# A change to a kernel

A Trainium2 kernel in raw Bass. Each change is traced through the code before it is run; then its result is given, and at the end why.

## The inputs

The reference program's inputs, by name, type and shape:

~~~text
x: float32 [12500, 128]
src: int32 [200000]
dst: int32 [200000]
edge_attr_64: float32 [200000, 64]
edge_weight: float32 [200000]
L0_gnn_weight: float32 [128, 128]
L0_gnn_weight_edge: float32 [64, 128]
L0_gnn_bias: float32 [128]
L1_gnn_W: float32 [128, 128]
L1_gnn_b: float32 [128]
~~~

## The kernel

This version passes the check below. Parts that the changes do not touch are left out, as marked.

~~~python
import concourse.bass as bass
from concourse import mybir
from contextlib import ExitStack
def gnn_two_layers(nc, x, src, dst, edge_attr, edge_w, w0, w0_edge, b0, w1, b1, out, h_tab, g_tab):
    f32 = mybir.dt.float32
    i32 = mybir.dt.int32
    ALU = mybir.AluOpType
    ACT = mybir.ActivationFunctionType
    AX = mybir.AxisListType
    P = 128
    N, D = x.shape
    E = src.shape[0]
    DE = edge_attr.shape[1]
    K = 4
    CH = K * P
    NC = E // CH
    TAIL = E - NC * CH
    TP = TAIL // K
    assert TP * K == TAIL and 0 < TP < P
    NCH = NC + 1
    U = 6
# ... lines 22 to 37 stand in the diff
    ctx = ExitStack()
    with ctx:
        def sb(name, shape, dt=f32):
            return ctx.enter_context(nc.sbuf_tensor(name, shape, dt))
        def sem(name):
            return ctx.enter_context(nc.semaphore(name))
        agg = sb("agg", [P, 2, NP])
        xs = sb("xs", [P, NB, D])
        dst_tab = sb("dst_tab", [P, K, TW])
        src_tab = sb("src_tab", [P, K, TW])
        w_tab = sb("w_tab", [P, K, TW])
# ... lines 49 to 83 stand in the diff
        rows_si = agg[:, 1, RL:2 * RL].bitcast(i32).rearrange("p (g e) -> p g e", g=5)
        rows_d = agg[:, 1, 2 * RL:3 * RL].rearrange("p (g e) -> p g e", g=5)
# ... lines 86 to 100 stand in the diff
        consts_in = sem("consts_in")
        ident_ok = sem("ident_ok")
        iota_ok = sem("iota_ok")
        pads_ok = sem("pads_ok")
# ... lines 105 to 111 stand in the diff
        var_ok = sem("var_ok")
        sqrt_ok = sem("sqrt_ok")
        affine_ok = sem("affine_ok")
        h_ready = sem("h_ready")
        h_out = sem("h_out")
        agg_zero = sem("agg_zero")
        we_t = sem("we_t")
        we_tc = sem("we_tc")
        wew_t = sem("wew_t")
        wew_ok = sem("wew_ok")
# ... lines 122 to 124 left out
        class Layer:
            def __init__(self, n):
                self.idx_ready = sem(f"idx_ready{n}")
                self.opened = sem(f"opened{n}")
                self.got = [sem(f"got{n}_{u}") for u in range(U)]
                self.s_ready = sem(f"s_ready{n}")
                self.win_ready = sem(f"win_ready{n}")
                self.added = sem(f"added{n}")
                self.xrel_ok = sem(f"xrel_ok{n}")
                self.sx_ready = sem(f"sx_ready{n}")
# ... lines 135 to 152 stand in the diff
        out_ok = sem("out_ok")
        out_done = sem("out_done")
        block = ctx.enter_context(nc.Block())
        def loop(eng, n, body, first=1):
            for i in range(first):
                body(i)
            with eng.Fori(first, n) as i:
                body(i)
# ... lines 161 to 166 stand in the diff
        gg = g_tab.rearrange("(b p) d -> p b d", p=P)
        @block.sync
        def _(sp):
            sp.wait_ge(rows_zero, 3)
            for i, (rows, a) in enumerate(((rows_si, src), (rows_di, dst), (rows_w, edge_w))):
                sp.dma_start(rows[:, 0:RG, :], a[0:RG * P * CH].rearrange("(g c e) -> c g e", g=RG, c=P)
                             ).then_inc(rows_in, 16)
                sp.dma_start(rows[0:RR, RG, :], a[RG * P * CH:NC * CH].rearrange("(c e) -> c e", c=RR)
                             ).then_inc(rows_in, 16)
                sp.dma_start(rows[0:1, RG + 1, 0:TAIL], a[NC * CH:E].rearrange("(c e) -> c e", c=1)
# ... lines 177 to 195 stand in the diff
                             .rearrange("(p k) d -> p (k d)", k=K)).then_inc(ef_in[u % EF], 16)
            loop(sp, IT, lambda i: [ef_load(i * U + u, u) for u in range(U)])
# ... lines 198 to 217 stand in the diff
        def _(pool):
            pool.memset(xs[:, NB - 1, :], 0.0).then_inc(x_zero, 1)
            for rows in (rows_si, rows_di, rows_w):
                pool.memset(rows[:, RG:RG + 2, :], 0).then_inc(rows_zero, 1)
            pool.memset(ident[:, :], 0.0).then_inc(ident_ok, 1)
# ... lines 223 to 233 stand in the diff
                pool.sem_inc(L.opened, 1)
                for k in range(K):
                    pool.indirect_dma_start(
# ... lines 237 to 269 stand in the diff
                               ACT.Copy).then_inc(L.idx_ready, 1)
            def step(L, i, u):
                c = i * U + u
                if L is L0:
                    ge(act, L0.added, 2 * (c - EF + 1))
                    act.wait_ge(ef_in[u % EF], 16 * (i * (U // EF) + u // EF + 1))
                    act.activation(es[:, u % EF, :, 0:DE], ef[:, u % EF, :].rearrange("p (k d) -> p k d", k=K),
                                   ACT.Copy).then_inc(es_ready, 1)
                    act.activation(es[:, u % EF, :, DE + 1:DX], w_tab[:, :, bass.ds(c, 1)], ACT.Copy
                                   ).then_inc(es_ready, 1)
                before = u + LEAD - U
                if before >= 0:
                    act.wait_ge(L.got[before], 16 * K * (i + 1))
                elif not (isinstance(i, int) and i == 0):
                    act.wait_ge(L.got[before + U], 16 * K * i)
                stage_idx(L, c + LEAD, u + LEAD)
            def tail_cols():
                act.wait_ge(L0.added, 2 * (NC - EF + 1))
                act.wait_ge(ef_in[0], 16 * (IT * (U // EF) + 1))
                act.activation(es[0:TP, 0, :, 0:DE], ef[0:TP, 0, :].rearrange("p (k d) -> p k d", k=K),
# ... lines 290 to 335 stand in the diff
            def link(ins):
# ... lines 337 to 392 stand in the diff
            start = dve.alloc_register("window_start")
            startx = dve.alloc_register("extra_window_start")
            def one_hot(L, dest, rel):
                for k in range(K):
                    d, w = rel(k)
                    if L is L0:
                        last = nc.vector.tensor_scalar(dest[:, k, :], iota, d, None, ALU.is_equal)
# ... lines 400 to 402 left out
            def add_window(L, at, ps, s):
                ops = [(D, 0)] if L is L1 else [(D, 0), (DX, 1)]
                for rows, plane in ops:
                    w = agg[0:rows, plane, bass.ds(at, P)]
                    nc.vector.tensor_tensor(w, w, ps[0:rows, plane * P:(plane + 1) * P], ALU.add).then_inc(s, 1)
            def build(L, c, u):
                ge(dve, L.win_ready, c - 1)
                col = bass.ds(c, 1)
                one_hot(L, S[:, u % 2], lambda k: (dst_tab[:, k, col], w_tab[:, k, col])).then_inc(L.s_ready, 1)
            def finish(L, c, u, packed_c):
# ... lines 413 to 418 left out
                with dve.If(n > 0):
# ... lines 420 to 423 left out
                    with dve.Fori(0, n):
                        dve.wait_ge(L.xrel_ok, dve.snap(writes, min_val=1))
# ... lines 426 to 430 left out
                        dve.wait_ge(L.xrel_ok, dve.snap(writes, min_val=1))
                        one_hot(L, SX, lambda k: (xrel[:, k:k + 1], w_tab[:, k, col])).then_inc(L.sx_ready, 1)
                        dve.wait_ge(L.winx_ready, dve.snap(extras, min_val=1))
                        add_window(L, dve.snap(startx, min_val=0, max_val=N - 1), winx, L.addedx)
                with dve.Else():
# ... lines 436 to 444 stand in the diff
                    build(L, i * U, 0)
                    for u in range(U):
# ... lines 447 to 525 stand in the diff
                last = nc.tensor.transpose(gt[0][0:1, place[g]:place[g] + n], packed[0:n, g:g + 1],
                                           ident[0:n, 0:n])
            last.then_inc(meta_t, 1)
# ... lines 529 to 544 stand in the diff
                    last = mm(ps[:, 0:P], ring[0:rows, slot, k * D:(k + 1) * D], tiles[0:rows, k, :],
                              start=(k == 0), stop=(k == K - 1))
                if L is L0:
                    for k in range(K):
                        last = mm(ps[0:DX, P:2 * P], es[0:rows, ti, k, :], tiles[0:rows, k, :],
                                  start=(k == 0), stop=(k == K - 1))
                last.then_inc(s, 1)
            def chunk(L, c, u, rows, fills, val):
                n = val & (P - 1)
                pe.wait_ge(L.got[u], 16 * K * fills)
# ... lines 555 to 559 left out
                with pe.If(n > 0):
                    with pe.Fori(0, n):
                        pe.reg_add(extras, extras, 1)
                        pe.wait_ge(L.sx_ready, pe.snap(extras, min_val=1))
# ... lines 564 to 610 stand in the diff
    import numpy as _np
    import concourse.bacc as _bacc
    from concourse import mybir as _mybir
    from concourse.bass_utils import run_bass_kernel_spmd as _run
# ... lines 615 to 628 left out
~~~

## The check

Each version is built for the chip and then run in the instruction-level simulator with its race detector on. The run must end, and the outputs must be finite and agree with the reference within bounds. A version can fail by a data race, a semaphore race, a deadlock, NaN or inf, wrong values, a read of memory that it has not written, or a refusal by the build. The simulator fills memory that was never written with NaN and refuses most reads of bytes that still belong to an earlier tile.

## Change 1, to the kernel above

~~~diff
--- before.py
+++ after.py
@@ -22,16 +22,21 @@
     IT = NC // U
     assert IT * U == NC
     EF = 3
-    LEAD = 4
+    LEAD = 5
     TW = NCH + LEAD - 1
     DX = DE + 2
     NB = -(-N // P)
     NT = N - (NB - 1) * P
     NP = (NB + 1) * P
-    G = 14
+    G = 7
     NG = NB // G
     assert NG * G == NB
-    H = G // 2
+    G4 = 4
+    B = 2 * G
+    NBT = NB // B
+    NM = IT + 1
+    PAD = 64
+    assert all((t * 147) >> 10 == t // G for t in range(NB + 1))
     RG = NC // P
     RR = NC - RG * P
     EPS = 1e-5
@@ -49,35 +54,42 @@
         ring = sb("ring", [P, U, K * D])
         ef = sb("ef", [P, EF, K * DE])
         es = sb("es", [P, EF, K, DX])
-        S = sb("S", [P, 2, K, P])
-        SX = sb("SX", [P, K, P])
+        SS = sb("SS", [P, 3, K, P])
+        S = SS[:, 0:2]
+        SX = SS[:, 2]
         xrel = sb("xrel", [P, K])
         idx = sb("idx", [P, U, K], i32)
         meta = sb("meta", [1, NCH], i32)
         ident = sb("ident", [P, P])
-        iota_i = sb("iota_i", [P, P], i32)
         w0_sb = sb("w0_sb", [P, D])
         w1_sb = sb("w1_sb", [P, D])
-        we_sb = sb("we_sb", [DE, D])
-        weT = sb("weT", [P, DE])
         wew = sb("wew", [P, D])
         b0_sb = sb("b0_sb", [P, D])
         b1_sb = sb("b1_sb", [P, D])
-        stage = sb("stage", [P, 2, 2, P])
-        tbuf = sb("tbuf", [P, 2, D])
-        stats = sb("stats", [P, NB, 6])
-        deg_rows = sb("deg_rows", [NB, 2, P])
-        mn = sb("mn", [P, 5])
-        mx = sb("mx", [P, 5])
-        span = sb("span", [P, 5], i32)
-        extra = sb("extra", [P, 5], i32)
-        packed = sb("packed", [P, 5])
-        v = sb("v", [P, 2, NB])
-        r = sb("r", [P, 2, NB])
-        q = sb("q", [P, 2, NB])
-        norms = sb("norms", [P, 2, NB])
-        scale = sb("scale", [P, NB])
-        shift = sb("shift", [P, NB])
+        pick = sb("pick", [P, 2])
+        stage = sb("stage", [P, G, 2, P])
+        gbuf = sb("gbuf", [P, G, D])
+        stats = sb("stats", [P, G, 6])
+        v = sb("v", [P, 2, G])
+        r = sb("r", [P, 2, G])
+        q = sb("q", [P, 2, G])
+        scale = sb("scale", [P, G])
+        shift = sb("shift", [P, G])
+        dinv = sb("dinv", [P, NB])
+        final = sb("final", [1, NM], i32)
+        pre = SS[:, :, :, :].rearrange("p a k n -> p (a k n)")
+        mn, mx, packed = pre[:, 0:5], pre[:, 5:10], pre[:, 10:15]
+        span, extra = pre[:, 15:20].bitcast(i32), pre[:, 20:25].bitcast(i32)
+        iota_i = pre[:, P:2 * P].bitcast(i32)
+        we_sb = pre[0:DE, 2 * P:3 * P]
+        weT = pre[:, 3 * P:3 * P + DE]
+        rowm = pre[0:1, 512:512 + NCH]
+        least = [pre[0:1, 1024:1024 + NM + PAD], pre[0:1, 1024 + NM + PAD:1024 + 2 * (NM + PAD)]]
+        group_i = pre[0:1, 1300:1300 + NM].bitcast(i32)
+        group_s = pre[0:1, 1366:1366 + NM].bitcast(i32)
+        ln = stage[:, :, :, :].rearrange("p g a n -> p (g a n)")
+        stats0 = ln[:, 0:6 * NB].rearrange("p (b s) -> p b s", s=6)
+        v0, r0, q0, u0, scale0, shift0 = (ln[:, (6 + n) * NB:(7 + n) * NB] for n in range(6))
         RL = 5 * CH
         assert 4 * RL <= NP and RL <= U * K * D
         rows_di = agg[:, 1, 0:RL].bitcast(i32).rearrange("p (g e) -> p g e", g=5)
@@ -86,15 +98,16 @@
         rows_s = agg[:, 1, 3 * RL:4 * RL].rearrange("p (g e) -> p g e", g=5)
         rows_w = ring[:, :, :].rearrange("p u e -> p (u e)")[:, 0:RL].rearrange("p (g e) -> p g e", g=5)
         hbuf = agg[:, 0, 0:NB * P].rearrange("p (b d) -> p b d", d=D)
-        gbuf = ring[:, :, :].rearrange("p u e -> p (u e)")[:, 0:G * D].rearrange("p (b d) -> p b d", d=D)
         bank = [ctx.enter_context(nc.psum_tensor(f"bank{i}", [P, 512], f32)) for i in range(8)]
         iota = bank[7][:, 0:P]
         win = [bank[0], bank[1]]
         winx = bank[2]
         tr = [bank[3], bank[4]]
-        zb = [bank[3], bank[4]]
         gt = [bank[5], bank[6]]
-        x_in = [sem(f"x_in{g}") for g in range(NG)]
+        def z(j):
+            return bank[3 + j // G4][:, (j % G4) * D:(j % G4 + 1) * D]
+        degs = bank[4][:, (G - G4) * D:(G - G4) * D + 2 * G].rearrange("p (g j) -> p g j", j=2)
+        x_in = [sem(f"x_in{g}") for g in range(NBT)]
         rows_zero = sem("rows_zero")
         x_zero = sem("x_zero")
         rows_in = sem("rows_in")
@@ -105,7 +118,6 @@
         iota_ps = sem("iota_ps")
         rows_f = sem("rows_f")
         meta_t = sem("meta_t")
-        meta_ok = sem("meta_ok")
         tab_t = sem("tab_t")
         tab_ok = sem("tab_ok")
         dchain = sem("dchain")
@@ -135,18 +147,26 @@
                 self.winx_ready = sem(f"winx_ready{n}")
                 self.addedx = sem(f"addedx{n}")
         L0, L1 = Layer(0), Layer(1)
-        deg_moved = sem("deg_moved")
+        rows_s_ok = sem("rows_s_ok")
+        rows_d_ok = sem("rows_d_ok")
+        mn_ok = sem("mn_ok")
+        st_ok = sem("st_ok")
+        final_ok = sem("final_ok")
+        pick_ok = sem("pick_ok")
+        staged = sem("staged")
         deg_t = sem("deg_t")
-        norms_ok = sem("norms_ok")
-        staged = sem("staged")
+        gvar_ok = sem("gvar_ok")
+        gsqrt_ok = sem("gsqrt_ok")
         z_ready = sem("z_ready")
         t_ok = sem("t_ok")
         x1_ok = sem("x1_ok")
-        st_ok = sem("st_ok")
+        gst_ok = sem("gst_ok")
+        gchain = sem("gchain")
+        gaffine_ok = sem("gaffine_ok")
         g_ready = sem("g_ready")
-        g_out = [sem("g_out0"), sem("g_out1")]
+        g_out = sem("g_out")
         g_t = sem("g_t")
-        g_seed = sem("g_seed")
+        seeded = sem("seeded")
         staged1 = sem("staged1")
         z1_ready = sem("z1_ready")
         t1_ok = sem("t1_ok")
@@ -161,6 +181,16 @@
         def ge(eng, s, val):
             if not (isinstance(val, int) and val <= 0):
                 eng.wait_ge(s, val)
+        def node_groups(eng, i, grp, work):
+            if isinstance(i, int) and i == 0:
+                return
+            n = eng.value_load(final[0:1, bass.ds(i, 1)], min_val=0, max_val=NG)
+            with eng.If(n > 0):
+                with eng.Fori(0, n):
+                    work()
+                    eng.reg_add(grp, grp, 1)
+            with eng.Else():
+                pass
         xg = x[0:(NB - 1) * P, :].rearrange("(b p) d -> p b d", p=P)
         og = out[0:(NB - 1) * P, :].rearrange("(b p) d -> p b d", p=P)
         hg = h_tab.rearrange("(b p) d -> p b d", p=P)
@@ -177,19 +207,19 @@
                              ).then_inc(rows_in, 16)
                 sp.dma_start(rows[0:1, RG + 1, TAIL:CH], a[E - CH + TAIL:E].rearrange("(c e) -> c e", c=1)
                              ).then_inc(rows_in, 16)
-            for g in range(NG):
-                lo, hi = g * G, min((g + 1) * G, NB - 1)
+            for g in range(NBT):
+                lo, hi = g * B, min((g + 1) * B, NB - 1)
                 sp.dma_start(xs[:, lo:hi, :], xg[:, lo:hi, :]).then_inc(x_in[g], 16)
             sp.wait_ge(x_zero, 1)
-            sp.dma_start(xs[0:NT, NB - 1, :], x[(NB - 1) * P:N, :]).then_inc(x_in[NG - 1], 16)
+            sp.dma_start(xs[0:NT, NB - 1, :], x[(NB - 1) * P:N, :]).then_inc(x_in[NBT - 1], 16)
             sp.dma_start(w0_sb[:, :], w0).then_inc(consts_in, 16)
             sp.dma_start(w1_sb[:, :], w1).then_inc(consts_in, 16)
-            sp.dma_start(we_sb[:, :], w0_edge).then_inc(consts_in, 16)
+            sp.dma_start(we_sb, w0_edge).then_inc(consts_in, 16)
             sp.dma_start(b0_sb[:, :], b0.partition_broadcast(P)).then_inc(consts_in, 16)
             sp.dma_start(b1_sb[:, :], b1.partition_broadcast(P)).then_inc(consts_in, 16)
-            for g in range(NG):
-                sp.wait_ge(h_ready, (g + 1) * G)
-                sp.dma_start(hg[:, g * G:(g + 1) * G, :], hbuf[:, g * G:(g + 1) * G, :]).then_inc(h_out, 16)
+            for g in range(NBT):
+                sp.wait_ge(h_ready, (g + 1) * B)
+                sp.dma_start(hg[:, g * B:(g + 1) * B, :], hbuf[:, g * B:(g + 1) * B, :]).then_inc(h_out, 16)
             def ef_load(c, u):
                 ge(sp, es_ready, 2 * (c - EF + 1))
                 sp.dma_start(ef[:, u % EF, :], edge_attr[bass.ds(c * CH, CH), :]
@@ -198,20 +228,11 @@
             sp.wait_ge(es_ready, 2 * (NC - EF + 1))
             sp.dma_start(ef[0:TP, 0, :], edge_attr[NC * CH:E, :].rearrange("(p k) d -> p (k d)", k=K)
                          ).then_inc(ef_in[0], 16)
-            sp.wait_ge(L0.added, 2 * NCH)
-            for j in range(2):
-                sp.dma_start(deg_rows[:, j, :], agg[DE + j:DE + j + 1, 1, 0:NB * P]
-                             .rearrange("o (b n) -> o b n", b=NB)).then_inc(deg_moved, 16)
-            def g_store(i):
-                for j in range(2):
-                    sp.wait_ge(g_ready, i * G + (j + 1) * H)
-                    sp.dma_start(gg[:, bass.ds(i * G + j * H, H), :], gbuf[:, j * H:(j + 1) * H, :]
-                                 ).then_inc(g_out[j], 16)
-            loop(sp, NG, g_store)
-            for g in range(NG):
-                lo, hi = g * G, min((g + 1) * G, NB - 1)
+            with sp.Fori(0, NG - 1) as g:
                 sp.wait_ge(out_ok, (g + 1) * G)
-                sp.dma_start(og[:, lo:hi, :], xs[:, lo:hi, :]).then_inc(out_done, 16)
+                sp.dma_start(og[:, bass.ds(g * G, G), :], xs[:, bass.ds(g * G, G), :]).then_inc(out_done, 16)
+            sp.wait_ge(out_ok, NB)
+            sp.dma_start(og[:, NB - G:NB - 1, :], xs[:, NB - G:NB - 1, :]).then_inc(out_done, 16)
             sp.dma_start(out[(NB - 1) * P:N, :], xs[0:NT, NB - 1, :]).then_inc(out_done, 16)
             sp.wait_ge(out_done, (NG + 1) * 16)
         @block.gpsimd
@@ -223,11 +244,21 @@
             pool.wait_ge(ident_ok, 1)
             pool.affine_select(out=ident[:, :], in_=ident[:, :], compare_op=ALU.not_equal, fill=1.0,
                                base=0, pattern=[[-1, P]], channel_multiplier=1).then_inc(ident_ok, 1)
-            pool.iota(iota_i[:, :], pattern=[[1, P]], base=0, channel_multiplier=0).then_inc(iota_ok, 1)
+            pool.iota(iota_i, pattern=[[1, P]], base=0, channel_multiplier=0).then_inc(iota_ok, 1)
             pool.memset(es[:, :, :, :], 1.0).then_inc(es_ones, 1)
             for tab in (dst_tab, src_tab, w_tab):
                 pool.memset(tab[:, :, NCH:TW], 0.0).then_inc(pads_ok, 1)
             pool.memset(wew[:, :], 0.0).then_inc(pads_ok, 1)
+            pool.memset(pick[:, :], 0.0).then_inc(pick_ok, 1)
+            pool.wait_ge(pick_ok, 1)
+            pool.affine_select(out=pick[:, :], in_=pick[:, :], compare_op=ALU.not_equal, fill=1.0,
+                               base=-DE, pattern=[[-1, 2]], channel_multiplier=1).then_inc(pick_ok, 1)
+            pool.wait_ge(mn_ok, 1)
+            for g in range(5):
+                pool.tensor_scalar(rows_d[:, g, :], rows_d[:, g, :], mn[:, g:g + 1], None, ALU.subtract
+                                   ).then_inc(rows_d_ok, 1)
+            pool.wait_ge(tab_t, 3 * K)
+            pool.memset(agg[:, 1, :], 0.0).then_inc(agg_zero, 1)
             def gathers(L, table, c, u, rows, added):
                 pool.wait_ge(L.idx_ready, c + 1)
                 ge(pool, L.added, added * (c - U + 1))
@@ -237,33 +268,35 @@
                         ring[0:rows, u, k * D:(k + 1) * D], None, table[:, :],
                         bass.IndirectOffsetOnAxis(ap=idx[0:rows, u, k:k + 1], axis=0),
                     ).then_inc(L.got[u], 16)
-            for L, table, done, added in ((L0, h_tab, [(h_out, 16 * NG)], 2),
-                                          (L1, g_tab, [(g_out[0], 16 * NG), (g_out[1], 16 * NG)], 1)):
+            for L, table, done, added in ((L0, h_tab, [(h_out, 16 * NBT)], 2),
+                                          (L1, g_tab, [(g_out, 16 * NG)], 1)):
                 for s, n in done:
                     pool.wait_ge(s, n)
-                if L is L1:
-                    pool.wait_ge(g_t, 2 * NG)
                 loop(pool, IT, lambda i: [gathers(L, table, i * U + u, u, P, added) for u in range(U)])
                 gathers(L, table, NC, 0, TP, added)
         @block.scalar
         def _(act):
+            def norm_rows(g):
+                act.wait_ge(affine_ok, g + 1)
+                with act.Fori(g * B, (g + 1) * B) as b:
+                    act.activation(hbuf[:, bass.ds(b, 1), :], xs[:, bass.ds(b, 1), :], ACT.Relu,
+                                   bias=shift0[:, bass.ds(b, 1)], scale=scale0[:, bass.ds(b, 1)]
+                                   ).then_inc(h_ready, 1)
             act.wait_ge(pads_ok, 4)
             for n in range(3 * K):
                 act.wait_ge(tab_t, n + 1)
                 tab = (src_tab, dst_tab, w_tab)[n // K]
                 act.activation(tab[:, n % K, 0:NCH], tr[n % 2][:, 0:NCH], ACT.Copy).then_inc(tab_ok, 1)
             act.wait_ge(we_t, 1)
-            act.activation(weT[:, :], gt[0][:, 0:DE], ACT.Copy).then_inc(we_tc, 1)
+            act.activation(weT, gt[0][:, 0:DE], ACT.Copy).then_inc(we_tc, 1)
             act.wait_ge(wew_t, 1)
             act.activation(wew[0:DE, :], gt[1][0:DE, 0:D], ACT.Copy).then_inc(wew_ok, 1)
-            act.wait_ge(var_ok, 1)
-            act.activation(q[:, 0, :], v[:, 0, :], ACT.Sqrt).then_inc(sqrt_ok, 1)
-            act.wait_ge(affine_ok, 1)
-            for g in range(NG):
-                with act.Fori(g * G, (g + 1) * G) as b:
-                    act.activation(hbuf[:, bass.ds(b, 1), :], xs[:, bass.ds(b, 1), :], ACT.Relu,
-                                   bias=shift[:, bass.ds(b, 1)], scale=scale[:, bass.ds(b, 1)]
-                                   ).then_inc(h_ready, 1)
+            for g in range(NBT):
+                act.wait_ge(var_ok, g + 1)
+                act.activation(q0[:, g * B:(g + 1) * B], v0[:, g * B:(g + 1) * B], ACT.Sqrt).then_inc(sqrt_ok, 1)
+                if g > 0:
+                    norm_rows(g - 1)
+            norm_rows(NBT - 1)
             def stage_idx(L, c, u):
                 s = u % U
                 act.activation(idx[:, s, :], src_tab[:, :, bass.ds(c, 1)].rearrange("p k o -> p (k o)"),
@@ -290,46 +323,47 @@
                                ACT.Copy).then_inc(es_ready, 1)
                 act.activation(es[0:TP, 0, :, DE + 1:DX], w_tab[0:TP, :, NC:NC + 1], ACT.Copy
                                ).then_inc(es_ready, 1)
+            grp = act.alloc_register("act_group")
+            def node_group0(added):
+                g = act.snap(grp, min_val=0, max_val=NG - 1)
+                act.wait_ge(L0.added, added)
+                for j in range(G):
+                    act.activation(stage[:, j, :, :], agg[:, :, bass.ds((g * G + j) * P, P)], ACT.Copy
+                                   ).then_inc(staged, 1)
+                for n in range(2):
+                    act.wait_ge(gvar_ok, g * 2 + (n + 1))
+                    w = 2 - n
+                    act.activation(q[:, 0:w, :], v[:, 0:w, :], ACT.Sqrt).then_inc(gsqrt_ok, 1)
+                act.wait_ge(gaffine_ok, g + 1)
+                for j in range(G):
+                    act.activation(gbuf[:, j:j + 1, :], xs[:, bass.ds(g * G + j, 1), :], ACT.Relu,
+                                   bias=shift[:, j:j + 1], scale=scale[:, j:j + 1]).then_inc(g_ready, 1)
+                act.wait_ge(g_ready, (g + 1) * G)
+                act.dma_start(gg[:, bass.ds(g * G, G), :], gbuf[:, :, :]).then_inc(g_out, 16)
+                act.wait_ge(g_out, g * 16 + 16)
+            def node_group1(added):
+                g = act.snap(grp, min_val=0, max_val=NG - 1)
+                act.wait_ge(L1.added, added)
+                for j in range(G):
+                    act.activation(stage[:, j, 0, :], agg[:, 0, bass.ds((g * G + j) * P, P)], ACT.Copy
+                                   ).then_inc(staged1, 1)
+                act.wait_ge(out_ok, (g + 1) * G)
             act.wait_ge(tab_ok, 3 * K)
             act.wait_ge(es_ones, 1)
-            for c in range(LEAD):
-                stage_idx(L0, c, c)
-            loop(act, IT, lambda i: [step(L0, i, u) for u in range(U)])
-            tail_cols()
-            act.wait_ge(var_ok, 2)
-            act.activation(q[:, :, :], v[:, :, :], ACT.Sqrt).then_inc(sqrt_ok, 1)
-            def stage_block(i):
-                for j in range(2):
-                    b = i * 2 + j
-                    ge(act, z_ready, b - 1)
-                    act.activation(stage[:, j, :, :], agg[:, :, bass.ds(b * P, P)], ACT.Copy
-                                   ).then_inc(staged, 1)
-            loop(act, NB // 2, stage_block)
-            act.wait_ge(var_ok, 3)
-            act.activation(q[:, 0, :], v[:, 0, :], ACT.Sqrt).then_inc(sqrt_ok, 1)
-            act.wait_ge(affine_ok, 2)
-            act.wait_ge(L0.added, 2 * NCH)
-            def g_rows(i):
-                for j in range(G):
-                    if j % H == 0:
-                        ge(act, g_out[j // H], 16 * i)
-                        ge(act, g_t, 2 * (i - 1) + j // H + 1)
-                    b = i * G + j
-                    act.activation(gbuf[:, j:j + 1, :], xs[:, bass.ds(b, 1), :], ACT.Relu,
-                                   bias=shift[:, bass.ds(b, 1)], scale=scale[:, bass.ds(b, 1)]
-                                   ).then_inc(g_ready, 1)
-            loop(act, NG, g_rows)
-            for c in range(LEAD):
-                stage_idx(L1, c, c)
-            loop(act, IT, lambda i: [step(L1, i, u) for u in range(U)])
-            def stage_block1(i):
-                for j in range(2):
-                    b = i * 2 + j
-                    ge(act, z1_ready, b - 1)
-                    act.activation(stage[:, j, 0, :], agg[:, 0, bass.ds(b * P, P)], ACT.Copy
-                                   ).then_inc(staged1, 1)
-            act.wait_ge(L1.added, NCH)
-            loop(act, NB // 2, stage_block1)
+            for L, adds, node_group in ((L0, 2, node_group0), (L1, 1, node_group1)):
+                act.reg_mov(grp, 0)
+                for c in range(LEAD):
+                    stage_idx(L, c, c)
+                def body(i):
+                    for u in range(U):
+                        step(L, i, u)
+                    node_groups(act, i, grp, lambda: node_group(adds * U * (i + 1)))
+                if L is L0:
+                    act.wait_ge(final_ok, 1)
+                loop(act, IT, body)
+                if L is L0:
+                    tail_cols()
+                node_groups(act, IT, grp, lambda: node_group(adds * NCH))
         @block.vector
         def _(dve):
             links = [0]
@@ -337,56 +371,76 @@
                 links[0] += 1
                 ins.then_inc(dchain, 1)
                 dve.wait_ge(dchain, links[0])
-            def group_stats(g):
-                with dve.Fori(g * G, (g + 1) * G) as b:
-                    dve.bn_stats(stats[:, bass.ds(b, 1), :].rearrange("p o s -> p (o s)"),
-                                 xs[:, bass.ds(b, 1), :].rearrange("p o d -> p (o d)")
-                                 ).then_inc(st_ok, 1)
-            def variances(n):
-                dve.wait_ge(st_ok, n * NB)
-                even, odd = stats[:, :, 1], stats[:, :, 4]
-                nc.vector.tensor_tensor(q[:, 1, :], even, odd, ALU.add)
-                nc.vector.tensor_tensor(r[:, 1, :], even, odd, ALU.subtract)
-                link(nc.vector.tensor_tensor(v[:, 1, :], stats[:, :, 2], stats[:, :, 5], ALU.add))
-                nc.vector.tensor_scalar(v[:, 0, :], v[:, 1, :], 1.0 / D, EPS, ALU.mult, ALU.add)
-                link(nc.vector.tensor_tensor(r[:, 0, :], r[:, 1, :], r[:, 1, :], ALU.mult))
-                nc.vector.scalar_tensor_tensor(out=v[:, 0, :], in0=r[:, 0, :], scalar=0.25, in1=v[:, 0, :],
-                                               op0=ALU.mult, op1=ALU.add).then_inc(var_ok, 1)
-            def rsqrt(n, vv, rr, qq):
-                dve.wait_ge(sqrt_ok, n)
-                link(nc.vector.reciprocal(rr, qq))
-                link(nc.vector.tensor_tensor(qq, rr, rr, ALU.mult))
-                link(nc.vector.tensor_tensor(qq, qq, vv, ALU.mult))
-                link(nc.vector.tensor_scalar(qq, qq, -0.5, 1.5, ALU.mult, ALU.add))
-                link(nc.vector.tensor_tensor(rr, rr, qq, ALU.mult))
+            def variance(lk, st, vv, mean2, a, b):
+                nc.vector.tensor_tensor(mean2, st[:, :, 1], st[:, :, 4], ALU.add)
+                nc.vector.tensor_tensor(a, st[:, :, 1], st[:, :, 4], ALU.subtract)
+                lk(nc.vector.tensor_tensor(b, st[:, :, 2], st[:, :, 5], ALU.add))
+                nc.vector.tensor_scalar(b, b, 1.0 / D, EPS, ALU.mult, ALU.add)
+                lk(nc.vector.tensor_tensor(a, a, a, ALU.mult))
+                return nc.vector.scalar_tensor_tensor(out=vv, in0=a, scalar=0.25, in1=b,
+                                                      op0=ALU.mult, op1=ALU.add)
+            def rsqrt(lk, vv, rr, qq):
+                lk(nc.vector.reciprocal(rr, qq))
+                lk(nc.vector.tensor_tensor(qq, rr, rr, ALU.mult))
+                lk(nc.vector.tensor_tensor(qq, qq, vv, ALU.mult))
+                lk(nc.vector.tensor_scalar(qq, qq, -0.5, 1.5, ALU.mult, ALU.add))
+                lk(nc.vector.tensor_tensor(rr, rr, qq, ALU.mult))
             dve.wait_ge(rows_in, 12 * 16)
-            nc.vector.tensor_copy(rows_s, rows_si).then_inc(rows_f, 1)
             link(nc.vector.tensor_copy(rows_d, rows_di))
-            nc.vector.tensor_reduce(mn[:, :], rows_d, AX.X, ALU.min)
-            link(nc.vector.tensor_reduce(mx[:, :], rows_d, AX.X, ALU.max))
-            link(nc.vector.tensor_tensor(span[:, :], mx[:, :], mn[:, :], ALU.subtract))
-            link(nc.vector.tensor_scalar(extra[:, :], span[:, :], 7, None, ALU.arith_shift_right))
-            nc.vector.scalar_tensor_tensor(out=packed[:, :], in0=mn[:, :], scalar=float(P), in1=extra[:, :],
+            nc.vector.tensor_reduce(mn, rows_d, AX.X, ALU.min)
+            link(nc.vector.tensor_reduce(mx, rows_d, AX.X, ALU.max))
+            nc.vector.tensor_tensor(span, mx, mn, ALU.subtract).then_inc(mn_ok, 1)
+            dve.wait_ge(mn_ok, 1)
+            link(nc.vector.tensor_scalar(extra, span, 7, None, ALU.arith_shift_right))
+            nc.vector.scalar_tensor_tensor(out=packed, in0=mn, scalar=float(P), in1=extra,
                                            op0=ALU.mult, op1=ALU.add).then_inc(rows_f, 1)
-            for g in range(5):
-                last = nc.vector.tensor_scalar(rows_d[:, g, :], rows_d[:, g, :], mn[:, g:g + 1], None,
-                                               ALU.subtract)
-            last.then_inc(rows_f, 1)
+            nc.vector.tensor_copy(rows_s, rows_si).then_inc(rows_s_ok, 1)
             dve.wait_ge(iota_ok, 1)
-            nc.vector.tensor_copy(iota, iota_i[:, :]).then_inc(iota_ps, 1)
-            for g in range(NG):
-                dve.wait_ge(x_in[g], 16 if g < NG - 1 else 32)
-                group_stats(g)
-            variances(1)
-            dve.wait_ge(meta_t, 1)
-            nc.vector.tensor_copy(meta[:, :], gt[0][0:1, 0:NCH]).then_inc(meta_ok, 1)
-            rsqrt(1, v[:, 0, :], r[:, 0, :], q[:, 0, :])
-            nc.vector.tensor_copy(scale[:, :], r[:, 0, :])
-            nc.vector.scalar_tensor_tensor(out=shift[:, :], in0=q[:, 1, :], scalar=-0.5, in1=r[:, 0, :],
-                                           op0=ALU.mult, op1=ALU.mult).then_inc(affine_ok, 1)
-            dve.wait_ge(tab_t, 3 * K)
-            nc.vector.memset(agg[:, 1, :], 0.0).then_inc(agg_zero, 1)
-            dve.wait_ge(h_out, 16 * NG)
+            nc.vector.tensor_copy(iota, iota_i).then_inc(iota_ps, 1)
+            def least_dst():
+                dve.wait_ge(meta_t, 1)
+                link(nc.vector.tensor_copy(meta[:, :], gt[0][0:1, 0:NCH]))
+                meta_sent = nc.vector.tensor_scalar(rowm.bitcast(i32), meta[:, :], 7, None, ALU.arith_shift_right)
+                link(meta_sent)
+                nc.vector.memset(least[0], float(NB * P))
+                link(nc.vector.memset(least[1], float(NB * P)))
+                nc.vector.tensor_reduce(least[0][:, 0:IT - 1], rowm.bitcast(i32)[:, U:NC]
+                                        .rearrange("o (i u) -> o i u", u=U), AX.X, ALU.min)
+                link(nc.vector.tensor_copy(least[0][:, IT - 1:IT], rowm.bitcast(i32)[:, NC:NCH]))
+                n, reach = 0, 1
+                while reach < NM:
+                    link(nc.vector.tensor_tensor(least[1 - n][:, 0:NM], least[n][:, 0:NM],
+                                                 least[n][:, reach:reach + NM], ALU.min))
+                    n, reach = 1 - n, 2 * reach
+                link(nc.vector.tensor_copy(group_i, least[n][:, 0:NM]))
+                link(nc.vector.tensor_scalar(group_s, group_i, 7, None, ALU.arith_shift_right))
+                link(nc.vector.tensor_scalar(group_i, group_s, 147.0, None, ALU.mult))
+                link(nc.vector.tensor_scalar(group_s, group_i, 10, None, ALU.arith_shift_right))
+                nc.vector.tensor_copy(final[:, 0:2], group_s[:, 0:2])
+                nc.vector.tensor_tensor(final[:, 2:NM], group_s[:, 2:NM], group_s[:, 1:NM - 1], ALU.subtract
+                                        ).then_inc(final_ok, 1)
+            def batch(a, g):
+                return a[:, g * B:(g + 1) * B]
+            def affine0(g):
+                dve.wait_ge(sqrt_ok, g + 1)
+                rr = batch(r0, g)
+                rsqrt(link, batch(v0, g), rr, batch(q0, g))
+                nc.vector.tensor_copy(batch(scale0, g), rr)
+                nc.vector.scalar_tensor_tensor(out=batch(shift0, g), in0=batch(u0, g), scalar=-0.5, in1=rr,
+                                               op0=ALU.mult, op1=ALU.mult).then_inc(affine_ok, 1)
+            for g in range(NBT):
+                dve.wait_ge(x_in[g], 16 if g < NBT - 1 else 32)
+                with dve.Fori(g * B, (g + 1) * B) as b:
+                    dve.bn_stats(stats0[:, bass.ds(b, 1), :].rearrange("p o s -> p (o s)"),
+                                 xs[:, bass.ds(b, 1), :].rearrange("p o d -> p (o d)")).then_inc(st_ok, 1)
+                if g > 0:
+                    affine0(g - 1)
+                dve.wait_ge(st_ok, (g + 1) * B)
+                variance(link, stats0[:, g * B:(g + 1) * B, :], batch(v0, g), batch(u0, g), batch(r0, g),
+                         batch(shift0, g)).then_inc(var_ok, 1)
+            affine0(NBT - 1)
+            least_dst()
+            dve.wait_ge(h_out, 16 * NBT)
             nc.vector.memset(agg[:, 0, :], 0.0).then_inc(agg_zero, 1)
             extras = dve.alloc_register("extras_seen")
             writes = dve.alloc_register("xrel_writes")
@@ -436,9 +490,68 @@
                     pass
                 dve.wait_ge(L.win_ready, c + 1)
                 add_window(L, at, win[u % 2], L.added)
-            def edge_loop(L):
+            LINKS = 16
+            def node_group0():
+                g = dve.snap(grp, min_val=0, max_val=NG - 1)
+                steps = [0]
+                def glink(ins):
+                    steps[0] += 1
+                    ins.then_inc(gchain, 1)
+                    dve.wait_ge(gchain, g * LINKS + steps[0])
+                dve.wait_ge(deg_t, g + 1)
+                glink(nc.vector.tensor_scalar(r[:, 1, :], degs[:, :, 1], 1.0, None, ALU.add))
+                nc.vector.tensor_scalar(v[:, 0, :], degs[:, :, 0], 1.0, None, ALU.max)
+                nc.vector.tensor_scalar(v[:, 1, :], r[:, 1, :], 1e-30, None, ALU.max).then_inc(gvar_ok, 1)
+                glink(nc.vector.tensor_scalar(scale[:, :], r[:, 1, :], 0.0, None, ALU.is_gt))
+                dve.wait_ge(gsqrt_ok, g * 2 + 1)
+                rsqrt(glink, v[:, :, :], r[:, :, :], q[:, :, :])
+                glink(nc.vector.tensor_tensor(dinv[:, bass.ds(g * G, G)], r[:, 1, :], scale[:, :], ALU.mult))
+                for j in range(G + 2):
+                    if j < G:
+                        dve.wait_ge(z_ready, g * G + (j + 1))
+                        nc.vector.scalar_tensor_tensor(out=gbuf[:, j, :], in0=z(j), scalar=r[:, 0, j:j + 1],
+                                                       in1=b0_sb[:, :], op0=ALU.mult, op1=ALU.add
+                                                       ).then_inc(t_ok, 1)
+                    if 0 <= j - 1 < G:
+                        relu_add(g, j - 1, t_ok, x1_ok)
+                    if 0 <= j - 2:
+                        dve.wait_ge(x1_ok, g * G + (j - 1))
+                        nc.vector.bn_stats(stats[:, j - 2, :], xs[:, bass.ds(g * G + (j - 2), 1), :]
+                                           .rearrange("p o d -> p (o d)")).then_inc(gst_ok, 1)
+                dve.wait_ge(gst_ok, (g + 1) * G)
+                variance(glink, stats[:, :, :], v[:, 0, :], r[:, 1, :], r[:, 0, :], v[:, 1, :]
+                         ).then_inc(gvar_ok, 1)
+                dve.wait_ge(gsqrt_ok, g * 2 + 2)
+                rsqrt(glink, v[:, 0, :], r[:, 0, :], q[:, 0, :])
+                glink(nc.vector.tensor_tensor(scale[:, :], r[:, 0, :], dinv[:, bass.ds(g * G, G)], ALU.mult))
+                nc.vector.scalar_tensor_tensor(out=shift[:, :], in0=r[:, 1, :], scalar=-0.5, in1=scale[:, :],
+                                               op0=ALU.mult, op1=ALU.mult).then_inc(gaffine_ok, 1)
+                dve.wait_ge(g_t, g + 1)
+                for n, w in ((0, G4), (1, G - G4)):
+                    nc.vector.tensor_copy(agg[:, 0, bass.ds((g * G + n * G4) * P, w * P)], gt[n][:, 0:w * P]
+                                          ).then_inc(seeded, 1)
+                assert steps[0] == LINKS, steps[0]
+            def relu_add(g, j, ts, done):
+                dve.wait_ge(ts, g * G + (j + 1))
+                xb = xs[:, bass.ds(g * G + j, 1), :].rearrange("p o d -> p (o d)")
+                nc.vector.scalar_tensor_tensor(out=xb, in0=gbuf[:, j, :], scalar=0.0, in1=xb,
+                                               op0=ALU.max, op1=ALU.add).then_inc(done, 1)
+            def node_group1():
+                g = dve.snap(grp, min_val=0, max_val=NG - 1)
+                for j in range(G + 1):
+                    if j < G:
+                        dve.wait_ge(z1_ready, g * G + (j + 1))
+                        nc.vector.scalar_tensor_tensor(out=gbuf[:, j, :], in0=z(j),
+                                                       scalar=dinv[:, bass.ds(g * G + j, 1)],
+                                                       in1=b1_sb[:, :], op0=ALU.mult, op1=ALU.add
+                                                       ).then_inc(t1_ok, 1)
+                    if j > 0:
+                        relu_add(g, j - 1, t1_ok, out_ok)
+            grp = dve.alloc_register("dve_group")
+            def edge_loop(L, node_group):
                 dve.reg_mov(extras, 0)
                 dve.reg_mov(writes, 0)
+                dve.reg_mov(grp, 0)
                 def body(i):
                     vals = [dve.value_load(meta[0:1, bass.ds(i * U + u, 1)], min_val=0, max_val=N * P)
                             for u in range(U)]
@@ -447,79 +560,26 @@
                         if u + 1 < U:
                             build(L, i * U + u + 1, u + 1)
                         finish(L, i * U + u, u, vals[u])
+                    node_groups(dve, i, grp, node_group)
                 loop(dve, IT, body)
                 val = dve.value_load(meta[0:1, NC:NC + 1], min_val=0, max_val=N * P)
                 build(L, NC, 0)
                 finish(L, NC, 0, val)
-            dve.wait_ge(meta_ok, 1)
+                node_groups(dve, IT, grp, node_group)
+            dve.wait_ge(consts_in, 5 * 16)
+            dve.wait_ge(final_ok, 1)
             dve.wait_ge(tab_ok, 3 * K)
+            dve.wait_ge(wew_ok, 1)
             dve.wait_ge(iota_ps, 1)
             dve.wait_ge(agg_zero, 2)
-            edge_loop(L0)
-            dve.wait_ge(deg_t, 1)
-            link(nc.vector.tensor_scalar(r[:, 1, :], gt[0][:, NB:2 * NB], 1.0, None, ALU.add))
-            nc.vector.tensor_scalar(v[:, 0, :], gt[0][:, 0:NB], 1.0, None, ALU.max)
-            nc.vector.tensor_scalar(v[:, 1, :], r[:, 1, :], 1e-30, None, ALU.max).then_inc(var_ok, 1)
-            link(nc.vector.tensor_scalar(scale[:, :], r[:, 1, :], 0.0, None, ALU.is_gt))
-            rsqrt(2, v[:, :, :], r[:, :, :], q[:, :, :])
-            nc.vector.tensor_copy(norms[:, 0, :], r[:, 0, :])
-            link(nc.vector.tensor_tensor(norms[:, 1, :], r[:, 1, :], scale[:, :], ALU.mult))
-            def z_affine(zs, ts, used, which, bias, b, j):
-                ge(dve, used, b - 1)
-                dve.wait_ge(zs, b + 1)
-                nc.vector.scalar_tensor_tensor(out=tbuf[:, j, :], in0=zb[j][:, 0:D],
-                                               scalar=norms[:, which, bass.ds(b, 1)], in1=bias[:, :],
-                                               op0=ALU.mult, op1=ALU.add).then_inc(ts, 1)
-            def relu_add(ts, s, b, j):
-                dve.wait_ge(ts, b + 1)
-                xb = xs[:, bass.ds(b, 1), :].rearrange("p o d -> p (o d)")
-                nc.vector.scalar_tensor_tensor(out=xb, in0=tbuf[:, j, :], scalar=0.0, in1=xb,
-                                               op0=ALU.max, op1=ALU.add).then_inc(s, 1)
-            def block_stats(b):
-                dve.wait_ge(x1_ok, b + 1)
-                nc.vector.bn_stats(stats[:, bass.ds(b, 1), :].rearrange("p o s -> p (o s)"),
-                                   xs[:, bass.ds(b, 1), :].rearrange("p o d -> p (o d)")).then_inc(st_ok, 1)
-            dve.wait_ge(consts_in, 5 * 16)
-            def mid(i):
-                for j in range(2):
-                    b = i * 2 + j
-                    z_affine(z_ready, t_ok, x1_ok, 0, b0_sb, b, j)
-                    if not (isinstance(b, int) and b == 0):
-                        relu_add(t_ok, x1_ok, b - 1, 1 - j)
-                        if not (isinstance(b, int) and b == 1):
-                            block_stats(b - 2)
-            loop(dve, NB // 2, mid)
-            relu_add(t_ok, x1_ok, NB - 1, 1)
-            block_stats(NB - 2)
-            block_stats(NB - 1)
-            variances(2)
-            rsqrt(3, v[:, 0, :], r[:, 0, :], q[:, 0, :])
-            link(nc.vector.tensor_tensor(scale[:, :], r[:, 0, :], norms[:, 1, :], ALU.mult))
-            nc.vector.scalar_tensor_tensor(out=shift[:, :], in0=q[:, 1, :], scalar=-0.5, in1=scale[:, :],
-                                           op0=ALU.mult, op1=ALU.mult).then_inc(affine_ok, 1)
-            def seed(i):
-                for j in range(2):
-                    dve.wait_ge(g_t, 2 * i + j + 1)
-                    b = i * G + j * H
-                    nc.vector.tensor_copy(agg[:, 0, bass.ds(b * P, 4 * P)], gt[0][:, :]).then_inc(g_seed, 1)
-                    nc.vector.tensor_copy(agg[:, 0, bass.ds((b + 4) * P, 3 * P)], gt[1][:, 0:3 * P]
-                                          ).then_inc(g_seed, 1)
-            loop(dve, NG, seed)
-            dve.wait_ge(g_seed, 4 * NG)
-            edge_loop(L1)
-            def fin(i):
-                for j in range(2):
-                    b = i * 2 + j
-                    z_affine(z1_ready, t1_ok, out_ok, 1, b1_sb, b, j)
-                    if not (isinstance(b, int) and b == 0):
-                        relu_add(t1_ok, out_ok, b - 1, 1 - j)
-            loop(dve, NB // 2, fin)
-            relu_add(t1_ok, out_ok, NB - 1, 1)
+            edge_loop(L0, node_group0)
+            dve.wait_ge(seeded, 2 * NG)
+            edge_loop(L1, node_group1)
         @block.tensor
         def _(pe):
             mm = nc.tensor.matmul
             pe.wait_ge(ident_ok, 2)
-            pe.wait_ge(rows_f, 3)
+            pe.wait_ge(rows_f, 1)
             groups = [(g, P) for g in range(RG)] + [(RG, RR), (RG + 1, 1)]
             place = [0, P, 2 * P, RG * P, NC]
             for g, n in groups:
@@ -529,16 +589,20 @@
             for n in range(3 * K):
                 rows, k = (rows_s, rows_d, rows_w)[n // K], n % K
                 ge(pe, tab_ok, n - 1)
+                if n == 0:
+                    pe.wait_ge(rows_s_ok, 1)
+                if n == K:
+                    pe.wait_ge(rows_d_ok, 5)
                 for g, m in groups:
                     last = nc.tensor.transpose(tr[n % 2][:, place[g]:place[g] + m],
                                                rows[0:m, g, :].rearrange("c (p k) -> c k p", k=K)[:, k, :],
                                                ident[0:m, 0:m])
                 last.then_inc(tab_t, 1)
             pe.wait_ge(consts_in, 5 * 16)
-            pe.wait_ge(meta_ok, 1)
-            nc.tensor.transpose(gt[0][:, 0:DE], we_sb[:, :], ident[0:DE, 0:DE]).then_inc(we_t, 1)
+            pe.wait_ge(final_ok, 1)
+            nc.tensor.transpose(gt[0][:, 0:DE], we_sb, ident[0:DE, 0:DE]).then_inc(we_t, 1)
             pe.wait_ge(we_tc, 1)
-            mm(gt[1][0:DE, 0:D], weT[:, :], w0_sb[:, :], start=True, stop=True).then_inc(wew_t, 1)
+            mm(gt[1][0:DE, 0:D], weT, w0_sb[:, :], start=True, stop=True).then_inc(wew_t, 1)
             extras = pe.alloc_register("extras_done")
             def sums(L, ps, slot, ti, tiles, rows, s):
                 for k in range(K):
@@ -564,47 +628,43 @@
                         sums(L, winx, u, u % EF, SX, rows, L.winx_ready)
                 with pe.Else():
                     pass
-            def edge_loop(L):
+            grp = pe.alloc_register("pe_group")
+            def node_group0():
+                g = pe.snap(grp, min_val=0, max_val=NG - 1)
+                pe.wait_ge(staged, (g + 1) * G)
+                for j in range(G):
+                    last = mm(degs[:, j, :], stage[:, j, 1, :], pick[:, :], start=True, stop=True)
+                last.then_inc(deg_t, 1)
+                for j in range(G):
+                    mm(z(j), stage[:, j, 0, :], w0_sb[:, :], start=True, stop=False)
+                    mm(z(j), stage[:, j, 1, :], wew[:, :], start=False, stop=True).then_inc(z_ready, 1)
+                pe.wait_ge(g_ready, (g + 1) * G)
+                for j in range(G):
+                    last = nc.tensor.transpose(gt[j // G4][:, (j % G4) * P:(j % G4 + 1) * P],
+                                               gbuf[:, j, :], ident[:, :])
+                last.then_inc(g_t, 1)
+            def node_group1():
+                g = pe.snap(grp, min_val=0, max_val=NG - 1)
+                for j in range(G):
+                    pe.wait_ge(staged1, g * G + (j + 1))
+                    mm(z(j), stage[:, j, 0, :], w1_sb[:, :], start=True, stop=True).then_inc(z1_ready, 1)
+            def edge_loop(L, node_group):
                 pe.reg_mov(extras, 0)
+                pe.reg_mov(grp, 0)
                 def body(i):
                     vals = [pe.value_load(meta[0:1, bass.ds(i * U + u, 1)], min_val=0, max_val=N * P)
                             for u in range(U)]
                     for u in range(U):
                         chunk(L, i * U + u, u, P, i + 1, vals[u])
+                    node_groups(pe, i, grp, node_group)
                 loop(pe, IT, body)
                 val = pe.value_load(meta[0:1, NC:NC + 1], min_val=0, max_val=N * P)
                 chunk(L, NC, 0, TP, IT + 1, val)
-            edge_loop(L0)
-            pe.wait_ge(deg_moved, 32)
-            for j in range(2):
-                last = nc.tensor.transpose(gt[0][:, j * NB:(j + 1) * NB], deg_rows[:, j, :], ident[0:NB, 0:NB])
-            last.then_inc(deg_t, 1)
+                node_groups(pe, IT, grp, node_group)
             pe.wait_ge(wew_ok, 1)
-            def mid(i):
-                for j in range(2):
-                    b = i * 2 + j
-                    pe.wait_ge(staged, b + 1)
-                    ge(pe, t_ok, b - 1)
-                    mm(zb[j][:, 0:D], stage[:, j, 0, :], w0_sb[:, :], start=True, stop=False)
-                    mm(zb[j][:, 0:D], stage[:, j, 1, :], wew[:, :], start=False, stop=True).then_inc(z_ready, 1)
-            loop(pe, NB // 2, mid)
-            def g_transpose(i):
-                for j in range(2):
-                    pe.wait_ge(g_ready, i * G + (j + 1) * H)
-                    ge(pe, g_seed, 2 * (2 * i + j))
-                    for m in range(H):
-                        last = nc.tensor.transpose(gt[m // 4][:, (m % 4) * P:(m % 4 + 1) * P],
-                                                   gbuf[:, j * H + m, :], ident[:, :])
-                    last.then_inc(g_t, 1)
-            loop(pe, NG, g_transpose)
-            edge_loop(L1)
-            def last_product(i):
-                for j in range(2):
-                    b = i * 2 + j
-                    pe.wait_ge(staged1, b + 1)
-                    ge(pe, t1_ok, b - 1)
-                    mm(zb[j][:, 0:D], stage[:, j, 0, :], w1_sb[:, :], start=True, stop=True).then_inc(z1_ready, 1)
-            loop(pe, NB // 2, last_product)
+            pe.wait_ge(pick_ok, 2)
+            edge_loop(L0, node_group0)
+            edge_loop(L1, node_group1)
 _INS = ["x", "src", "dst", "edge_attr_64", "edge_weight", "L0_gnn_weight", "L0_gnn_weight_edge", "L0_gnn_bias",
         "L1_gnn_W", "L1_gnn_b"]
 def kernel(**inputs):
~~~

### Trace

1. Hunks in order.
   - LEAD becomes 5 and G becomes 7. G4, B=14, NBT, NM and PAD are new.
   - S and SX become views of SS. Start-up scratch moves into `pre`, a view of SS. `ln` and the `*0` names are views of stage. gbuf leaves ring.
   - z(0..3) lie in bank3. z(4..6) and degs lie in bank4.
   - New semaphores are added, plus the helper `node_groups`.
   - SP loads x and stores h_tab by B. Its degree moves and g_store go.
   - Pool gains pick, the rows_d subtraction and the memset of agg plane 1.
   - ACT, DVE and PE process node groups inside both edge loops. DVE computes `final`.

2. Sizes. `place` has five entries, so RG=3. The offsets 1300 and 1366 leave 66 columns for group_i. With NM=66, IT=65, NC=390 and NCH=391. `4 * RL <= NP` needs NB>=79 and B divides NB; x has 12500 rows, so NB=98. NB=98 is used below, with D=128 and DE=64 assumed.

3. Does SBUF fit? In bytes per partition: agg 101376, xs 50176, tables 3*6320=18960, ring 12288, ef 3072, es 3168, SS 6144, xrel and idx 112, meta 1564, ident 512, five 512-byte constants 2560, pick 8, stage 7168, gbuf 3584, stats 168, v/r/q 168, scale/shift 56, dinv 392, final 264. The sum is 211740, against about 208 KiB. Rounding adds a few hundred bytes at most. It fits narrowly.

4. Do the `pre` views overlap? Columns are mn..extra 0..25, iota_i 128..256, we_sb 256..384, weT 384..448, rowm 512..903, least 1024..1154 and 1154..1284, group_i 1300..1366, group_s 1366..1432. They are disjoint and below 1536. The first one_hot overwrites them after waits on final_ok, tab_ok 12, wew_ok and iota_ps. tab_ok implies Pool's rows_d_ok reads of mn ended, and wew_ok ends PE's reads. Closed. `ln` uses 12*98=1176 of 1792 columns.

5. Does LEAD=5 overwrite a live index? At u=0 `before` is -1, so ACT waits `L.got[5] >= 64*i` before writing slot 5. At u=1 it waits got[0] at 64*(i+1) and writes slot 0. The last staged column is 389+5=394 and TW=395. Closed by those waits.

6. Start-up cycle? DVE raises mn_ok after linked reductions. Pool then changes rows_d and raises rows_d_ok to 5. PE needs it only at n=K. Pool zeros plane 1 after tab_t 12, when all row reads are over. DVE does not wait for Pool before rows_s_ok. No cycle, and agg_zero reaches 2 once, from both writers.

7. Is `final` right? The reduction fills least columns 0..63 from chunks 6..389, column 64 from chunk 390, and column 65 keeps NB*P. Steps 1,2,4,...,64 make suffix minima, and the last read ends at 64+66=130, the width. Value 12544>>7=98, 98*147=14406, >>10 gives 14=NG. Body 0 is skipped and final[1] is cumulative, so the counts sum to 14. A later window starts at or beyond the suffix minimum, so it cannot touch a finished group.

8. Chains in node_group0. glinks: 1 + 1 + 5 + 1 + 2 + 5 + 1 = 16 = LINKS. gvar_ok reaches 2g+1 then 2g+2, matching ACT. For g=0, stage is filled, PE multiplies, DVE writes gbuf and xs, ACT rewrites gbuf after gaffine_ok, and stores it. ACT waits g_out before another group, while DVE waits g_t before leaving this one. The buffer turns over safely. Final values g=13: g_out 224, seeded 28, matching Pool and DVE.

9. Does L1 begin on live ring or idx? Column IT of final is at least 1, since chunk 390's minimum lies below NB*P. ACT therefore waits `L0.added` at 2*391 before the last group. Pool's L1 gathers wait g_out 224. Closed.

10. New matmul operands: pick gets ones at rows 64 and 65, columns 0 and 1, from base=-DE. degs is [128,2] at columns 384+2j of bank4. z(4..6) occupy columns 0..383. Bytes are disjoint and each accumulation pair is finished before the next start=True, so no partial sum is cleared.

11. What separates PE writes from DVE reads of these banks? The removed code had `ge(pe, t_ok, b - 1)` and `ge(pe, t1_ok, b - 1)` with alternating banks 3 and 4. PE wrote block b only after block b-2 was read from that bank. The new code has neither wait.
   In node_group1, first trip, g=0: PE waits staged1 1, writes z(0) in bank3 and raises z1_ready to 1. DVE waits `z1_ready, g * G + (j + 1)` = 1 and reads z(0), bank3 columns 0..127. PE meanwhile needs only staged1 2, raised by ACT with no DVE dependence, and writes z(1), bank3 columns 128..255. Nothing orders that read and write.
   Middle trip: reading z(4) meets the write of z(5) in bank4. Last trip j=6 has no following write, but DVE may still be reading z(5) while PE writes z(6).

12. Does node_group0 have it too? `deg_t` lets DVE read bank4 columns 384..397 while PE goes on through z(0..3) to z(4) in bank4. No wait holds PE. z(0) reads are also unordered with later bank3 writes, though DVE normally arrives late after its sqrt wait. So the deg read is a possible conflict too.

13. Are disjoint columns enough? The Trainium skill's PSUM page states that two engines on one bank and quadrant at once collide even at different columns, and that guarding must be by bank. All 128 partitions are used, so all quadrants coincide. Neither z_ready nor z1_ready covers the following matmul. The suspicion in step 11 stands.

14. Weighing. Index logic, counts, aliases and space close. What remains is PE writing a bank that DVE reads, present in every L1 node group and possible in L0 groups. Values would stay right if only bytes mattered, which leaves some chance that the checker accepts it. The forecast is a PSUM bank conflict, reported as a race.

Verdict before the run: it fails with a data race (chance of passing: 42 in 100).

### Result

The version deadlocked.

~~~text
DeadlockException: Deadlock detected!
simulate(): machine quiescent with 28 timeline(s) still parked — deadlock:
  core 0 I-1748: parked on SemWait { wait: SyncWait { sync_type: semaphore, id: 121, ant_name: Some("sqrt_ok"), wait_mode: sem_ge_imm, wait_value: Some(1), wait_reg: None }, receive_overhead_ns: 7 }
  core 0 I-248: parked on SemWait { wait: SyncWait { sync_type: semaphore, id: 124, ant_name: Some("h_out"), wait_mode: sem_ge_imm, wait_value: Some(112), wait_reg: None }, receive_overhead_ns: 8 }
  core 0 I-5140: parked on SemWait { wait: SyncWait { sync_type: semaphore, id: 169, ant_name: Some("final_ok"), wait_mode: sem_ge_imm, wait_value: Some(1), wait_reg: None }, receive_overhead_ns: 29 }
[cut]
~~~

## Trying a fix

The cut message prints three parks: `sqrt_ok` at 1, `h_out` at 112 and `final_ok` at 1. DVE is in `affine0(0)`, waiting for ACT's first Sqrt. ACT must first pass `act.wait_ge(we_t, 1)`. PE raises `we_t` only after `pe.wait_ge(final_ok, 1)`, and DVE raises `final_ok` in `least_dst()`, called after `affine0(NBT - 1)`. These three waits close a cycle. The `h_out` wait, 16*7, only follows from the missing stores. The change replaced `meta_ok`, raised before `rsqrt(1, ...)`, by `final_ok`, raised after every affine batch. PE still needs the meta copy finished before it rewrites `gt[0]`, so the wait must stay. With ACT's order kept, its increment must come before the first `sqrt_ok` wait. Calling `least_dst()` before the batch loop does this without new semaphores.

~~~diff
--- before.py
+++ after.py
@@ -429,4 +429,5 @@
                 nc.vector.scalar_tensor_tensor(out=batch(shift0, g), in0=batch(u0, g), scalar=-0.5, in1=rr,
                                                op0=ALU.mult, op1=ALU.mult).then_inc(affine_ok, 1)
+            least_dst()
             for g in range(NBT):
                 dve.wait_ge(x_in[g], 16 if g < NBT - 1 else 32)
@@ -440,5 +441,4 @@
                          batch(shift0, g)).then_inc(var_ok, 1)
             affine0(NBT - 1)
-            least_dst()
             dve.wait_ge(h_out, 16 * NBT)
             nc.vector.memset(agg[:, 0, :], 0.0).then_inc(agg_zero, 1)
~~~

`least_dst()` needs only `meta_t`, which PE raises after `rows_f` 1, so `final_ok` no longer depends on ACT. PE then raises `we_t` and `wew_t`, and ACT reaches its Sqrt. The `least` and group columns of `pre` are disjoint from `we_sb`, `weT` and `mn`, and `dchain` still counts in emitted order. No space or count changes. The node groups have not yet run; their shared z banks or another hidden ordering fault could still fail the check. Chance of passing: 71 in 100.

The patched version failed with a data race.

~~~text
PsumBankConflict: PSUM bank conflict (core 0): DVE READ(bank4) and the earlier PE WRITE(bank4) both use PSUM bank 4, partitions 0-31, and nothing orders them: the earlier instruction is PE instruction #947 and engine DVE is only synchronized with PE instructions through #938. Two engines may not access one 2048-byte PSUM bank within the same 32-partition quadrant at the same time, reads included and whether or not their bytes overlap (here partitions 0-127 on PE and 0-127 on DVE): the bank is one single-ported RAM per partition and the hardware does not arbitrate. On trn2 the NEFF runs to completion and NRT reports TRAINIUM_NC_ERROR_TYPE_PSUM_COLLISION (NRT_EXEC_COMPLETED_WITH_ERR, code 1004), a colliding read can return corrupted data and a colliding Activation or DVE write is mostly dropped; measured for every pairing of a PE write, an Activation read or write and a DVE read or write in one block, clean across quadrants and across banks. Order the two with a semaphore wait, or put them on different banks. (neuron-cc's scheduler fences such pairs, in a pass concourse does not run; T
~~~

### A second try, on top of the first

The first fault is gone and the run reaches the node groups. The second is the one steps 11 and 12 suspected. In `node_group0` the wait on `deg_t` orders DVE with PE only through the last degree product. If that is #938, eight products fill z(0..3), and the first product of z(4) is #947, in bank 4, while DVE reads `degs` there. The change put `degs` beside z(4..6) and dropped the waits on `t_ok` and `t1_ok`, so the z reads of both layers have the same slip. A repair must keep each bank's reads apart from its writes. `winx`, bank 2, is idle in a node group: earlier reads precede `L0.added`, and later writes follow `g_ready`. For z, DVE must wait until PE has finished the whole bank: G4 products for bank 3, G for bank 4.

~~~diff
--- before.py
+++ after.py
@@ -107,5 +107,5 @@
         def z(j):
             return bank[3 + j // G4][:, (j % G4) * D:(j % G4 + 1) * D]
-        degs = bank[4][:, (G - G4) * D:(G - G4) * D + 2 * G].rearrange("p (g j) -> p g j", j=2)
+        degs = winx[:, 0:2 * G].rearrange("p (g j) -> p g j", j=2)
         x_in = [sem(f"x_in{g}") for g in range(NBT)]
         rows_zero = sem("rows_zero")
@@ -509,5 +509,5 @@
                 for j in range(G + 2):
                     if j < G:
-                        dve.wait_ge(z_ready, g * G + (j + 1))
+                        dve.wait_ge(z_ready, g * G + (G4 if j < G4 else G))
                         nc.vector.scalar_tensor_tensor(out=gbuf[:, j, :], in0=z(j), scalar=r[:, 0, j:j + 1],
                                                        in1=b0_sb[:, :], op0=ALU.mult, op1=ALU.add
@@ -541,5 +541,5 @@
                 for j in range(G + 1):
                     if j < G:
-                        dve.wait_ge(z1_ready, g * G + (j + 1))
+                        dve.wait_ge(z1_ready, g * G + (G4 if j < G4 else G))
                         nc.vector.scalar_tensor_tensor(out=gbuf[:, j, :], in0=z(j),
                                                        scalar=dinv[:, bass.ds(g * G + j, 1)],
~~~

PE needs nothing from the z reads to finish its seven products, so the larger counts cannot deadlock. The next group's z writes follow `g_ready` in layer 0, and `out_ok` through `staged1` in layer 1. The degree products use `start=True` on an idle bank, so no sum is lost, and no space is added. The `gt` banks are already ordered by `g_t` and the next `g_ready`. The remaining risk is a fault later in the node groups, which no run has yet reached. Chance of passing: 82 in 100.

The patched version passed the check.

The run confirms both patches together; the patched version was not run on a chip. They cure both faults. The early `least_dst()` holds back DVE's first statistics until `meta_t`, and the z waits give up DVE's read of z(j) while PE still writes that bank. A DVE read of bank 3 beside PE's writes of bank 4 stays possible. The `winx` move and the two z waits were not tested alone. The start-up cycle could also be opened at ACT's `act.wait_ge(we_t, 1)`.

## Why change 1 failed

Each engine runs its own stream in order, and a wait blocks what follows. Before the change the same ACT order was safe, because DVE raised `meta_ok` before its first wait on `sqrt_ok`. No increment from outside can break the cycle, so a chip would hang as well. The Trainium skill's page on debugging hangs names unsatisfiable semaphore waits as a usual cause.

The second fault falls under the PSUM rule of step 13: a bank is guarded as a whole in each quadrant, not by columns. Before the change, alternating banks and the `t_ok` and `t1_ok` waits kept PE off a bank that DVE still read, and the degrees reached DVE through a transpose into `gt[0]`, bank 5, which no z product writes.

The trace in hindsight. Step 6 asked "Start-up cycle?" and answered "No cycle" after following only mn_ok, rows_d_ok, rows_s_ok, tab_t and agg_zero. No step visited PE's change from `pe.wait_ge(meta_ok, 1)` to `pe.wait_ge(final_ok, 1)`. Listing ACT's waits in order (we_t, wew_t, var_ok) beside DVE's `affine0` calls ahead of `least_dst()` shows the cycle. Step 4 named the final_ok and wew_ok waits only as protection for `pre`. Step 14's statement "What remains is PE writing a bank that DVE reads" was therefore false, since the start-up cycle also remained.

The forecast of a data race named a real fault that the first run never reached. Once the cycle was gone, the second run reported the conflict on bank 4, as steps 12 and 13 reasoned. The patched version lacks it. The z reads of bank 3 and of layer 1, step 11, were mended in the same patch, before any run had reported them.

To carry over. When a change replaces the semaphore one engine waits on by one raised later in another engine's stream, list each engine's start-up waits and increments in program order and follow the new wait back until it ends or closes on itself.
